# A change to a kernel

A Trainium2 kernel in Tile for eight cores. Each change is traced through the code before it is run; then its result is given, and at the end why.

## The inputs

From the reference program:

~~~python
kernel_name = 'mk_adaln_d1_jaxref_r4_66d669'
~~~

The reference program's inputs, by name, type and shape, before any split over the cores:

~~~text
L0_attn_hidden_states: bfloat16 [16, 512, 256]
L0_attn_Wq: bfloat16 [256, 256]
L0_attn_bq: bfloat16 [256]
L0_attn_Wk: bfloat16 [256, 256]
L0_attn_bk: bfloat16 [256]
L0_attn_Wv: bfloat16 [256, 256]
L0_attn_bv: bfloat16 [256]
L0_attn_dist_emb: bfloat16 [511, 16]
L0_attn_Wo: bfloat16 [256, 256]
L0_attn_bo: bfloat16 [256]
L0_attn_ln_gamma: bfloat16 [256]
L0_attn_ln_beta: bfloat16 [256]
L0_ffn_w_router: bfloat16 [8, 256]
L0_ffn_b_router: bfloat16 [8]
L0_ffn_w_experts: bfloat16 [8, 256, 256]
L0_ffn_b_experts: bfloat16 [8, 256]
L0_c: bfloat16 [16, 256]
L0_wmod: bfloat16 [256, 1536]
~~~

## The kernel

This version passes the check below. Parts that the changes do not touch are left out, as marked.

~~~python
from contextlib import ExitStack
import concourse.bass as bass
from concourse import mybir
from concourse.kernels.custom_comms.mesh import tile_mesh_allgather_device
BF = mybir.dt.bfloat16
F32 = mybir.dt.float32
ALU = mybir.AluOpType
ACTF = mybir.ActivationFunctionType
AX = mybir.AxisListType
ET = mybir.EngineType
EXP_SHIFT = -20.0
ZLO, ZHI = 1e-30, 1e30
def input_shard_spec():
    c = ("core_a", "core_b", "hbm")
    return {"L0_attn_hidden_states": (c, None, None), "L0_c": (c, None)}
def ap_of(base, offset, dims):
    return bass.AP(tensor=base.tensor, offset=base.offset + offset, ap=[list(base.ap[0])] + dims)
class Kern:
    def __init__(self, tc, ins, es):
        self.tc, self.nc, self.ins, self.es = tc, tc.nc, ins, es
        self.big = es.enter_context(tc.sbuf_pool(name="big", bufs=1))
        self.cst = es.enter_context(tc.sbuf_pool(name="cst", bufs=1))
        self.dr = es.enter_context(tc.tile_pool(name="dr", bufs=1, space=bass.MemoryType.DRAM))
        self.ps, self.nS = None, 3
    def open_ps(self, name, nS):
        if self.ps is not None:
            self.psc.__exit__(None, None, None)
        self.psc = self.tc.psum_pool(name=name, bufs=1, reuse_waits="tile") if name else None
        self.ps = self.psc.__enter__() if name else None
        self.nS = nS
    def S(self, shape=None, dt=F32):
        return self.ps.tile(shape or [128, 2, 512], dt, tag="S", bufs=self.nS, name="S")
    def B(self, shape=None, dt=F32):
        return self.ps.tile(shape or [128, 512], dt, tag="B", bufs=6, name="B")
    def W(self, shape=None, dt=F32):
        return self.ps.tile(shape or [128, 512], dt, tag="W", bufs=1, name="W")
    def copy(self, eng, out, in_):
        nc = self.nc
        if eng == "a":
            nc.scalar.activation(out=out, in_=in_, func=ACTF.Copy)
        elif eng == "v":
            nc.vector.tensor_copy(out=out, in_=in_)
        else:
            nc.gpsimd.tensor_copy(out=out, in_=in_)
    def bias_copy(self, eng, out, in_, bias):
        nc = self.nc
        if eng == "a":
            nc.scalar.activation(out=out, in_=in_, func=ACTF.Identity, bias=bias, scale=1.0)
        else:
            nc.vector.tensor_scalar(out=out, in0=in_, scalar1=bias, scalar2=None, op0=ALU.add)
    def setup(self):
# ... lines 52 to 55 left out
        ident = cst.tile([128, 128], BF, name="ident")
# ... lines 57 to 59 left out
        self.ident = ident
        idf = cst.tile([128, 128], F32, name="idf")
        nc.gpsimd.tensor_copy(out=idf[:], in_=ident[:])
        self.idf = idf
        x = early.tile([128, 8, 256], BF, name="x")
# ... lines 65 to 67 left out
        c4 = early.tile([4, 128], BF, name="c4")
        nc.scalar.dma_start(out=c4[:], in_=g("c").rearrange("b (k p) -> (b k) p", p=128))
        wmod = early.tile([128, 2, 1536], BF, name="wmod")
# ... lines 71 to 75 left out
        for n, q in (("Wk", nc.scalar), ("Wq", nc.sync), ("Wv", nc.sync)):
            wr[n] = early.tile([128, 2, 256], BF, name="w" + n)
        wload = lambda n, q: q.dma_start(out=wr[n][:], in_=g("attn_" + n).rearrange("(k p) f -> p k f", p=128))
        wload("Wk", nc.sync)
        E_sb = early.tile([128, 4, 16], BF, name="E_sb")
        nc.vector.memset(E_sb[:], 0.0)
        brow = early.tile([32, 4, 32], BF, name="brow")
# ... lines 83 to 91 left out
        rows = cst.tile([128, 3, 256], BF, name="rows")
# ... lines 93 to 98 left out
        gam = cst.tile([128, 2, 256], BF, name="gam")
        nc.sync.dma_start(out=gam[:, 0, :], in_=g("attn_ln_gamma").partition_broadcast(128))
        nc.sync.dma_start(out=gam[:, 1, :], in_=g("attn_ln_beta").partition_broadcast(128))
        self.Wo = cst.tile([128, 2, 256], BF, name="Wo")
        nc.sync.dma_start(out=self.Wo[:], in_=g("attn_Wo").rearrange("(k p) f -> p k f", p=128))
        self.bexp = cst.tile([128, 256], BF, name="bexp")
        nc.vector.memset(self.bexp[:], 0.0)
        nc.sync.dma_start(out=self.bexp[0:8, :], in_=g("ffn_b_experts"))
        wro = early.tile([8, 256], BF, name="wro")
        nc.sync.dma_start(out=wro[:], in_=g("ffn_w_router"))
        ones = cst.tile([128, 128], BF, name="ones")
# ... lines 110 to 112 left out
        self.zer = cst.tile([128, 272], BF, name="zer")
        nc.vector.memset(self.zer[:], 0.0)
        st = early.tile([128, 8, 6], F32, name="st")
        mv = early.tile([128, 8, 2], F32, name="mv")
        rs = early.tile([128, 8], F32, name="rs")
        nb = early.tile([128, 8], F32, name="nb")
        xn = early.tile([128, 8, 256], F32, name="xn")
        def ln_a(b):
            o = slice(4 * b, 4 * b + 4)
            for t in range(4 * b, 4 * b + 4):
                nc.vector.bn_stats(out=st[:, t, :], in_=x[:, t, :])
            for t in range(4 * b, 4 * b + 4):
                nc.vector.bn_aggr(out=mv[:, t, :], in_=st[:, t, :])
            self.rstd(rs[:, o], mv[:, o, 1], 1e-5)
        def ln_b(b):
            o = slice(4 * b, 4 * b + 4)
            nc.vector.scalar_tensor_tensor(out=nb[:, o], in0=mv[:, o, 0], scalar=-1.0, in1=rs[:, o], op0=ALU.mult, op1=ALU.mult)
            for t in range(4 * b, 4 * b + 4):
                if t % 2:
                    nc.scalar.activation(out=xn[:, t, :], in_=x[:, t, :], func=ACTF.Identity, scale=rs[:, t : t + 1], bias=nb[:, t : t + 1])
                else:
                    nc.vector.tensor_scalar(out=xn[:, t, :], in0=x[:, t, :], scalar1=mv[:, t, 0:1], scalar2=rs[:, t : t + 1],
                                            op0=ALU.subtract, op1=ALU.mult)
# ... lines 136 to 138 left out
        e1 = early.tile([128, 2, 2], F32, name="e1")
# ... lines 140 to 142 left out
        sT = early.tile([128, 2, 2], BF, name="sT")
        nc.vector.tensor_tensor(out=sT[:], in0=cpv, in1=e1[:], op=ALU.mult)
        modT = cst.tile([128, 12, 2], F32, name="modT")
        self.modT = modT
        def mod(lo, hi, one):
            mp = self.ps.tile([128, 12, 2], F32, tag="C", bufs=1, name="mp")
            for et in range(lo, hi):
                for k in range(2):
                    mm(mp[:, et, :], lhsT=wmod[:, k, et * 128 : (et + 1) * 128], rhs=sT[:, k, :], start=(k == 0), stop=(k == 1))
            nc.vector.tensor_copy(out=modT[:, lo:hi], in_=mp[:, lo:hi])
            nc.vector.tensor_scalar(out=modT[:, one : one + 2, :], in0=modT[:, one : one + 2, :], scalar1=1.0, scalar2=None, op0=ALU.add)
# ... lines 154 to 158 left out
        for n, eng in (("Wk", nc.vector), ("Wq", nc.gpsimd)):
            wp[n] = early.tile([128, 2, 16, 2, 16], BF, name="p" + n)
            for k in range(2):
                eng.tensor_copy(out=wp[n][:, k], in_=wr[n][:, k].rearrange("p (h d) -> p h d", h=16).unsqueeze(2).to_broadcast([128, 16, 2, 16]))
        e4 = early.tile([128, 4, 4, 2, 16], BF, name="e4")
# ... lines 164 to 166 left out
        biasT = early.tile([128, 13], F32, name="biasT")
# ... lines 168 to 170 left out
        Tf = cst.tile([128, 1024], BF, name="Tf")
        T = cst.tile([128, 1024], BF, name="T")
        hm = early.tile([128, 1], F32, name="hmask")
        nc.vector.tensor_scalar(out=hm[:], in0=biasT[:, 8:9], scalar1=-1.0, scalar2=1.0, op0=ALU.mult, op1=ALU.add)
        self.Tf, self.T = Tf, T
        hT = cst.tile([128, 2, 1024], BF, name="hT")
        self.hT = hT
        self.qP = cst.tile([128, 4, 2, 512], BF, name="qP")
        self.kP = cst.tile([128, 4, 2, 512], BF, name="kP")
        def do_hT(b):
            for k in range(2):
                tp = self.B()
                for j in range(4):
                    nc.tensor.transpose(tp[:, j * 128 : (j + 1) * 128], xn[:, 4 * b + j, k * 128 : (k + 1) * 128], idf[:])
                o = hT[:, k, 512 * b : 512 * b + 512]
                if k == 0:
                    nc.vector.tensor_scalar(out=o, in0=tp[:], scalar1=modT[:, 2 + k, b : b + 1],
                                            scalar2=modT[:, k, b : b + 1], op0=ALU.mult, op1=ALU.add)
                else:
                    nc.scalar.activation(out=o, in_=tp[:], func=ACTF.Identity, scale=modT[:, 2 + k, b : b + 1],
                                         bias=modT[:, k, b : b + 1])
        def proj(n, b, h2):
            for hq in (2 * h2, 2 * h2 + 1):
                p = self.B()
                for k in range(2):
                    mm(p[:], lhsT=wp[n][:, k, 4 * hq : 4 * hq + 4].rearrange("p g s d -> p (g s d)"),
                       rhs=hT[:, k, 512 * b : 512 * b + 512], start=(k == 0), stop=(k == 1))
                if n == "Wk":
                    hi = early.tile([128, 512], BF, tag="hi", bufs=3, name="hi")
                    nc.scalar.activation(out=hi[:], in_=p[:], func=ACTF.Identity, scale=biasT[:, 8:9], bias=biasT[:, 9 + hq : 10 + hq])
                    nc.vector.scalar_tensor_tensor(out=self.kP[:, hq, b, :], in0=p[:], scalar=biasT[:, 4 + hq : 5 + hq],
                                                   in1=hi[:], op0=ALU.add, op1=ALU.subtract)
                else:
                    self.bias_copy("av"[hq % 2], self.qP[:, hq, b, :], p[:], biasT[:, hq : hq + 1])
        do_hT(0)
# ... lines 206 to 209 left out
        for c in range(4):
            nc.tensor.transpose(pt[:, c * 128 : (c + 1) * 128], e4[:, c].rearrange("p r s d -> p (r s d)"), ident[:])
        nc.vector.tensor_copy(out=Tf[:, 0:256], in_=pt[:, 255:511])
        nc.vector.tensor_copy(out=Tf[:, 256:767], in_=pt[:, 0:511])
        nc.gpsimd.tensor_copy(out=Tf[:, 767:1023], in_=Tf[:, 766:767].to_broadcast([128, 256]))
        proj("Wk", 0, 1)
        do_hT(1)
        proj("Wq", 0, 0)
        proj("Wq", 0, 1)
        nc.gpsimd.tensor_scalar(out=T[:, 0:1023], in0=ap_of(Tf[:], 1022, [[-1, 1023]]), scalar1=hm[:], scalar2=None, op0=ALU.mult)
        proj("Wq", 1, 0)
        proj("Wq", 1, 1)
        Qd = self.early1.tile([128, 32, 4, 32], BF, name="Qd")
        self.Qd = Qd
        n = 0
        for r in range(4):
            for gg in range(4):
                o = Qd[32 * r : 32 * r + 32].rearrange("p (q g b) j m -> p g q (b j) m", q=4, g=4)[:, gg]
                i = self.qP[32 * gg : 32 * gg + 32].rearrange("p q b (j r m) -> p r q (b j) m", j=4, r=4)[:, r]
                self.copy("vpvvavpvvapvavpv"[n], o, i)
                n += 1
        proj("Wk", 1, 0)
        proj("Wk", 1, 1)
        self.V = cst.tile([128, 8, 16, 17], BF, name="V")
        nc.gpsimd.memset(self.V[:, :, :, 16:17], 1.0)
        for t2 in range(0, 8, 2):
            p = self.B([128, 2, 256])
            for tt in range(2):
                t = t2 + tt
                for k in range(2):
                    mm(p[:, tt, :], lhsT=hT[:, k, 128 * t : 128 * t + 128], rhs=wr["Wv"][:, k, :], start=(k == 0), stop=False)
                mm(p[:, tt, :], lhsT=ones[:], rhs=rows[:, 0, :], start=False, stop=True)
            self.copy("va"[t2 // 2 % 2], self.V[:, t2 : t2 + 2, :, 0:16], p[:].rearrange("p t (h d) -> p t h d", h=16))
        sel = cst.tile([128, 8, 128], BF, name="sel")
        nc.gpsimd.memset(sel[:], 1.0)
# ... lines 245 to 248 left out
        wrT = cst.tile([128, 2, 8], BF, name="wrT")
        for k in range(2):
            nc.tensor.transpose(wt[:, k * 8 : k * 8 + 8], wro[:, k * 128 : (k + 1) * 128], ident[0:8, 0:8])
        nc.vector.tensor_copy(out=wrT[:], in_=wt[:, 0:16].rearrange("p (k e) -> p k e", k=2))
        self.wrT = wrT
        mod(6, 10, 8)
        sB = early.tile([128, 2, 2, 128], BF, name="sB")
        nc.gpsimd.tensor_copy(out=sB[:], in_=sT[:].unsqueeze(3).to_broadcast([128, 2, 2, 128]))
        self.GG = cst.tile([128, 2, 3, 256], BF, name="GG")
        sg = cst.tile([128, 2, 256], BF, name="sg")
        for b in range(2):
            gp = self.B([128, 2, 256])
            for q, c0 in enumerate((512, 1280)):
                for k in range(2):
                    mm(gp[:, q, :], lhsT=sB[:, k, b, :], rhs=wmod[:, k, c0 : c0 + 256], start=(k == 0), stop=(k == 1))
            nc.scalar.activation(out=self.GG[:, b, 0:3:2, :], in_=gp[:], func=ACTF.Copy)
        def rest():
            P = nc.gpsimd
            for b in range(2):
                G = self.GG[:, b, 0:3:2, :]
                P.tensor_scalar(out=sg[:], in0=G, scalar1=0.0, scalar2=0.5, op0=ALU.is_ge, op1=ALU.subtract)
                yield
                P.tensor_tensor(out=G, in0=G, in1=sg[:], op=ALU.mult)
                yield
                P.tensor_scalar(out=G, in0=G, scalar1=0.125, scalar2=4.0, op0=ALU.max, op1=ALU.mult)
                yield
                P.tensor_tensor(out=G, in0=G, in1=sg[:], op=ALU.mult)
                yield
                for q in (1, 0):
                    P.tensor_tensor(out=self.GG[:, b, q, :], in0=self.GG[:, b, 0, :], in1=gam[:, q, :], op=ALU.mult)
                    yield
        return rest()
    def d_tile(self, m, gp, eng):
        nc = self.nc
        d = self.S()
        for c in (0, 1, -1, 2, -2, 3, -3):
            n = 4 - abs(c)
            j0 = max(0, c)
            i0 = j0 - c
            for lp in range(2):
                r = 2 * gp + lp
                l0 = 32 * r + m
                v0 = 511 - l0 - 128 * c
                nc.tensor.matmul(ap_of(d[:, lp, :], i0 * 128 + j0 * 32, [[160, n], [1, 32]]),
                                 lhsT=self.T[32 * r : 32 * r + 32, v0 : v0 + 128],
                                 rhs=ap_of(self.Qd[32 * r : 32 * r + 32], j0 * 32 + m, [[32, n], [128, 2], [256, 16]]), start=True, stop=True)
        l0 = 64 * gp + m
        dv = d[:].rearrange("p a (ij b h) -> p b a ij h", b=2, h=16)
        for b in range(2):
            self.copy(eng, ap_of(self.relq[b][:], l0, [[32, 2], [128, 16], [2048, 16]]), dv[:, b])
    def k_unit(self, u, eng):
        nc = self.nc
        b, hq, i, gp = u
        y0 = 0 if i < 2 else 128
        N = 383 if i == 0 else 511
        w0 = 384 - 128 * i + y0
        ks = self.wk.tile([128, 2, 640], BF, tag="ks" + eng, bufs=3, name="ks")
        s = self.S()
        for gg in range(2):
            r = 2 * gp + gg
            nc.tensor.matmul(s[:, gg, 0:N], lhsT=self.kP[32 * r : 32 * r + 32, hq, b, 128 * i : 128 * i + 128],
                             rhs=self.Tf[32 * r : 32 * r + 32, w0 : w0 + N], start=True, stop=True)
        self.copy(eng, ks[:, :, y0 : y0 + N], s[:, :, 0:N])
        if (b, hq) not in self.kds:
            self.kds[b, hq] = self.dr.tile([128, 4, 4, 640], BF, tag="kd%d_%d" % (b, hq), name="kd")
        return u, ks
    def k_half(self, u, gg, ks):
        b, hq, i, gp = u
        y0 = 0 if i < 2 else 128
        N = 383 if i == 0 else 511
        w0 = 384 - 128 * i + y0
        r = 2 * gp + gg
        s = self.W()
        self.nc.tensor.matmul(s[:, 0:N], lhsT=self.kP[32 * r : 32 * r + 32, hq, b, 128 * i : 128 * i + 128],
                              rhs=self.Tf[32 * r : 32 * r + 32, w0 : w0 + N], start=True, stop=True)
        self.copy("v", ks[:, gg, y0 : y0 + N], s[:, 0:N])
    def k_fill(self, u, ks):
        i = u[2]
        if i == 0:
            self.copy("p", ks[:, :, 383:639], ks[:, :, 382:383].to_broadcast([128, 2, 256]))
        elif i == 1:
            self.copy("p", ks[:, :, 511:639], ks[:, :, 510:511].to_broadcast([128, 2, 128]))
        else:
            self.copy("p", ks[:, :, 0:128], ks[:, :, 511:639])
    def k_write(self, u, ks):
        b, hq, i, gp = u
        self.nc.sync.dma_start(out=self.kds[b, hq][:, 2 * gp : 2 * gp + 2, i, 0:639], in_=ks[:, :, 0:639])
    def acc(self, b, hq, i):
        src = self.kds[b, hq][:]
        skew = bass.AP(tensor=src.tensor, offset=src.offset + 640 * i + 127, ap=[[10239, 128], [2560, 4], [1, 512]])
        self.nc.gpsimd.dma_start(out=self.relq[b][:, 4 * hq : 4 * hq + 4, i, :], in_=skew, accum_op=ALU.add)
    def s_qk(self, us):
        ss = []
        for b, hq, i, gp in us:
            for gg in range(2):
                r = 2 * gp + gg
                s = self.ps.tile([128, 512], F32, tag="S1", bufs=6, name="S")
                self.nc.tensor.matmul(s[:], lhsT=self.kP[32 * r : 32 * r + 32, hq, b, 128 * i : 128 * i + 128],
                                      rhs=self.qP[32 * r : 32 * r + 32, hq, b, :], start=True, stop=False)
                ss.append(s)
        return ss[0:2], ss[2:4]
    def s_unit(self, u, s):
        nc = self.nc
        b, hq, i, gp = u
        pr = self.wk3.tile([128, 2, 512], BF, tag="pr", bufs=4, name="pr")
        for gg in range(2):
            nc.tensor.matmul(s[gg][:], lhsT=self.ident[:], rhs=self.relq[b][:, 4 * hq + 2 * gp + gg, i, :], start=False, stop=True)
        for gg in range(2):
            nc.scalar.activation(out=pr[:, gg, :], in_=s[gg][:], func=ACTF.Exp, scale=0.25, bias=EXP_SHIFT)
        return pr
    def pv(self, u, pr, C):
        nc = self.nc
        b, hq, i, gp = u
        h0 = 4 * hq + 2 * gp
        for gg in range(2):
            for lt in range(4):
                nc.tensor.matmul(C[:, lt, 2 * gp + gg, :], lhsT=pr[:, gg, 128 * lt : 128 * lt + 128],
                                 rhs=self.V[:, 4 * b + i, h0 + gg, :], start=False,
                                 stop=(i == 3 and gp == 1 and gg == 1 and lt == 3))
    def new_C(self):
        C = self.ps.tile([128, 4, 4, 17], F32, tag="C", bufs=1, name="C")
        self.nc.tensor.matmul(C[:].rearrange("p a b c -> p (a b c)"), lhsT=self.zer[:, 0:128], rhs=self.zer[:], start=True, stop=False)
        return C
    def fin(self, b, hq, C):
        nc = self.nc
        z = self.Z[:, b, hq]
        nc.vector.tensor_copy(out=z, in_=C[:, :, :, 16])
        rec = self.rec
        nc.vector.reciprocal(out=rec[:], in_=z)
        o = self.ctxn[:, b, :, hq * 64 : hq * 64 + 64].rearrange("p l (g d) -> p l g d", g=4)
        nc.vector.tensor_tensor(out=o, in0=C[:, :, :, 0:16], in1=rec[:].unsqueeze(3).to_broadcast([128, 4, 4, 16]), op=ALU.mult)
    def rstd(self, out, var, eps):
        nc = self.nc
        nc.vector.tensor_scalar(out=out, in0=var, scalar1=eps, scalar2=None, op0=ALU.add)
        nc.scalar.activation(out=out, in_=out, func=ACTF.Ln)
        nc.scalar.activation(out=out, in_=out, func=ACTF.Exp, scale=-0.5)
    def wt_steps(self, pool):
        nc = self.nc
        n = 0
        for e2 in range(0, 8, 4):
            we = self.we
            nc.sync.dma_start(out=we[:], in_=self.ins["L0_ffn_w_experts"][e2 : e2 + 4].rearrange("e (o p) d -> p e o d", p=128))
            for k in range(2):
                for h in range(2):
                    yield
                for h in range(2):
                    w = self.S([128, 2, 2, 128], BF)
                    for e in range(2):
                        for o in range(2):
                            nc.tensor.transpose(w[:, e, o, :], we[:, 2 * h + e, o, 128 * k : 128 * k + 128], self.ident[:])
                    self.copy("va"[n % 2], self.WT[:, k, e2 + 2 * h : e2 + 2 * h + 2, :], w[:].rearrange("p e o c -> p e (o c)"))
                    n += 1
                    yield
    def tail_pre(self, b, late):
        nc = self.nc
        xr = late.tile([128, 4, 256], BF, tag="xr", bufs=1, name="xr")
        nc.sync.dma_start(out=xr[:], in_=self.ins["L0_attn_hidden_states"][b].rearrange("(t p) e -> p t e", p=128))
        mT = late.tile([128, 512], BF, name="mT%d" % b)
        nc.gpsimd.memset(mT[:], 0.0)
        yield 0, 2
        xg = late.tile([128, 4, 256], F32, name="xg%d" % b)
        for h in range(2):
            o = slice(2 * h, 2 * h + 2)
            nc.gpsimd.tensor_tensor(out=xg[:, o, :], in0=xr[:, o, :], in1=self.GG[:, b, 1, :].unsqueeze(1).to_broadcast([128, 2, 256]), op=ALU.add)
        self.pre[b] = xg, mT
        yield 0, 0
    def tail(self, b, h, last, late, res):
        nc = self.nc
        V, A, G = nc.vector, nc.scalar, nc.gpsimd
        mm = nc.tensor.matmul
        P = (lambda shape, dt=F32: self.ps.tile(shape, dt, tag="B%d" % h, bufs=2, name="B")) if last else self.W
        xg, mT = self.pre[b]
        sx = "%d" % h
        tl = lambda shape, dt, name, **kw: late.tile(shape, dt, name=name + sx, **kw)
        t0 = 2 * h
        def lock():
            while not last and self.wbusy:
                yield None
            self.wbusy = True
        tok = slice(256 * h, 256 * h + 256)
        cT = tl([128, 2, 2, 128], BF, "cT")
# ... lines 430 to 437 left out
        for t in range(2):
            for k in range(2):
                nc.tensor.transpose(cp[:, k, t, :], self.ctxn[:, b, t0 + t, 128 * k : 128 * k + 128], self.ident[:])
        yield 0, 1
        self.copy("a" if last else "v", cT[:], cp[:])
        self.wbusy = False
        yield 0.33, 1
        yield from lock()
        hp = P([128, 2, 256])
        for t in range(2):
            tk = slice(512 * b + 128 * (t0 + t), 512 * b + 128 * (t0 + t) + 128)
            for k in range(2):
                mm(hp[:, t, 128 * k : 128 * k + 128], lhsT=self.hT[:, k, tk], rhs=self.ident[:], start=(k == 0 and t == 0), stop=False)
            mm(hp[:, t, :], lhsT=self.ones[:], rhs=self.rows[:, 1, :], start=False, stop=False)
        for t in range(2):
# ... lines 453 to 494 left out
        for k in range(2):
            s1, s2 = self.modT[:, 8 + k, b : b + 1], self.modT[:, 6 + k, b : b + 1]
            V.tensor_scalar(out=h2F[:, k, :], in0=tp[:, k, :], scalar1=s1, scalar2=s2, op0=ALU.mult, op1=ALU.add)
            if last:
                A.activation(out=h2T[:, k, :], in_=tp[:, k, :], func=ACTF.Identity, scale=s1, bias=s2)
            else:
                if k:
                    self.wbusy = False
                yield 0.45, 0
        if not last:
            V.tensor_copy(out=h2T[:], in_=h2F[:])
            yield 0.33, 0
        V.tensor_tensor(out=h2L[:], in0=h2F[:], in1=h2T[:], op=ALU.subtract)
        yield 0.6, 1
        yield from lock()
        lp = P([128, 2, 8])
        for t in range(2):
            for k in range(4):
                mm(lp[:, t, :], lhsT=(h2T, h2L)[k // 2][:, k % 2, 128 * t : 128 * t + 128], rhs=self.wrT[:, k % 2, :], start=(k == 0 and t == 0), stop=False)
            mm(lp[:, t, :], lhsT=self.ones[:], rhs=self.rows[:, 2, 0:8], start=False, stop=(t == 1))
        yield 0, 1
        lg = tl([128, 2, 8], F32, "lg")
        self.copy("v", lg[:], lp[:])
        self.wbusy = False
        m8 = tl([128, 2, 8], F32, "m8")
# ... lines 520 to 524 left out
        def mask_rows():
            yield from lock()
            kp = P([8, 256], BF)
            for t in range(2):
                nc.tensor.transpose(kp[:, 128 * t : 128 * t + 128], mk[:, t, :], self.ident[:])
            yield 0, 1
            self.copy("a" if last else "v", mT[0:8, tok], kp[:])
            self.wbusy = False
        if not last:
            yield from mask_rows()
        mB = tl([128, 8, 256], BF, "mB")
        def hmask(e):
            hm = tl([128, 2, 256], BF, "hm", bufs=8)
            V.tensor_tensor(out=hm[:], in0=h2T[:], in1=mB[:, e, :].unsqueeze(1).to_broadcast([128, 2, 256]), op=ALU.mult)
            return hm
        if last:
            hms = []
            for eq in range(4):
                mb = P([128, 2, 256])
                for i in range(2):
                    for t in range(2):
                        mm(mb[:, i, 128 * t : 128 * t + 128], lhsT=mk[:, t, 2 * eq + i : 2 * eq + i + 1].to_broadcast([128, 128]), rhs=self.ident[:],
                           start=(i == 0 and t == 0), stop=(i == 1 and t == 1))
                self.copy("a", mB[:, 2 * eq : 2 * eq + 2, :], mb[:])
                for e in range(2 * eq, 2 * eq + 2):
                    hms.append(hmask(e))
            yield from mask_rows()
            res[b, h] = hms, x1
        else:
            md = self.dr.tile([8, 256], BF, name="md" + sx)
            nc.sync.dma_start(out=md[:], in_=mT[0:8, tok])
            yield 0.2, 3
            m0 = md[:]
            nc.sync.dma_start(out=mB[:], in_=bass.AP(tensor=m0.tensor, offset=m0.offset, ap=[[0, 128], [256, 8], [1, 256]]))
            yield 0, 3
            hms = []
# ... lines 561 to 565 left out
    def ffn(self, b, h, ts, late, r, eng):
# ... lines 567 to 569 left out
        y = self.ps.tile([128, n, 256], F32, tag="Y", bufs=4, name="y")
        mT = self.pre[b][1]
        for i, t in enumerate(ts):
            nc.tensor.matmul(y[:, i, :], lhsT=mT[:, 256 * h + 128 * t : 256 * h + 128 * t + 128], rhs=self.bexp[:], start=(i == 0), stop=False)
        for e in range(8):
            for i, t in enumerate(ts):
                for k in range(2):
                    nc.tensor.matmul(y[:, i, :], lhsT=hms[e][:, k, 128 * t : 128 * t + 128], rhs=self.WT[:, k, e, :], start=False,
                                     stop=(e == 7 and k == 1 and i == n - 1))
        ob = late.tile([128, 256 * n + 2], BF, name="ob%d%d%d" % (b, h, ts[0]))
        o1 = late.tile([128, 2, 256], F32, tag="o1", bufs=2, name="o1")
        nc.vector.tensor_tensor(out=o1[:, 0:n, :], in0=y[:], in1=self.GG[:, b, 2, :].unsqueeze(1).to_broadcast([128, n, 256]), op=ALU.mult)
        eng.tensor_tensor(out=ob[:, 0 : 256 * n].rearrange("p (t e) -> p t e", t=n), in0=o1[:, 0:n, :], in1=x1[:, ts[0] : ts[0] + n, :], op=ALU.add)
        return ob
    def z_check(self, late):
        nc = self.nc
        Z = self.Z[:].rearrange("p a b c d -> p (a b c d)")
        ok = late.tile([128, 2, 128], F32, name="zok")
        self.bad = late.tile([128, 2], BF, name="zbad")
        lo = late.tile([128, 1], F32, name="zlo")
        nc.vector.tensor_scalar(out=ok[:, 0, :], in0=Z, scalar1=ZLO, scalar2=None, op0=ALU.is_ge)
        nc.vector.scalar_tensor_tensor(out=ok[:, 1, :], in0=Z, scalar=ZHI, in1=ok[:, 0, :], op0=ALU.is_le, op1=ALU.mult)
        nc.vector.tensor_reduce(out=lo[:], in_=ok[:, 1, :], axis=AX.X, op=ALU.min)
        nc.vector.tensor_scalar(out=self.bad[:], in0=lo[:].to_broadcast([128, 2]), scalar1=-1.0, scalar2=1.0, op0=ALU.mult, op1=ALU.add)
    def build(self, outdst):
        tc, nc = self.tc, self.nc
        self.Z = self.cst.tile([128, 2, 4, 4, 4], F32, name="Z")
        self.WT = self.cst.tile([128, 2, 8, 256], BF, name="WT")
        self.ctxn = self.cst.tile([128, 2, 4, 256], BF, name="ctxn")
        units = [(b, hq, i, gp) for b in range(2) for hq in range(4) for i in range(4) for gp in range(2)]
        r1 = tc.sbuf_pool(name="r1", bufs=1, side="right")
        p1 = r1.__enter__()
        e1 = tc.sbuf_pool(name="early1", bufs=1, side="right")
        self.early1 = e1.__enter__()
        self.we = self.early1.tile([128, 4, 2, 256], BF, name="we")
        manual = tc.manual_schedule(engines={ET.PE, ET.Activation, ET.DVE, ET.SP, ET.Pool})
        manual.__enter__()
        self.open_ps("ps0", 3)
        with tc.sbuf_pool(name="early", bufs=1) as early:
            self.early = early
            rest = self.setup()
        wt = self.wt_steps(self.early1)
        wk = tc.sbuf_pool(name="wk", bufs=1, side="right")
        self.wk = wk.__enter__()
        r0 = tc.sbuf_pool(name="r0", bufs=1, reuse_waits="tile")
        p0 = r0.__enter__()
        self.relq = [p0.tile([128, 16, 4, 512], BF, name="relq0"), p1.tile([128, 16, 4, 512], BF, name="relq1")]
        LR, LP = 8, 2
        NK, KP = 50, 2
        self.kds, prs = {}, {}
        kq = iter(range(64))
        pend = []
        def k_next(eng):
            n = next(kq, None)
            if n is not None:
                pend.append(self.k_unit(units[n], eng))
        def k_flush():
            while pend:
                kk = pend.pop(0)
                self.k_fill(*kk)
                self.k_write(*kk)
        self.open_ps("ps1", 4)
        nd = nk = 0
        for gp in range(2):
            for m in range(32):
                self.d_tile(m, gp, "avava"[nd % 5])
                if nd * NK // 64 != (nd + 1) * NK // 64:
                    k_next("va"[nk % 2])
                    k_flush()
                    nk += 1
                if nd % 3 == 1:
                    next(wt, None)
                if nd % 4 == 3:
                    next(rest, None)
                nd += 1
        for _ in wt:
            pass
        seq = [(b, hq, i) for b in range(2) for hq in range(4) for i in range(4)]
        for n in range(KP):
            k_next("va"[n % 2])
        for n in range(5):
            self.acc(*seq[n])
        k_flush()
        for n in range(5, LR):
            self.acc(*seq[n])
        wk.__exit__(None, None, None)
        e1.__exit__(None, None, None)
        self.open_ps("ps2", 3)
        wk3 = tc.sbuf_pool(name="wk3", bufs=1, side="right", reuse_waits="tile")
        self.wk3 = wk3.__enter__()
        self.rec = self.wk3.tile([128, 4, 4], F32, name="rec")
        wk2 = tc.sbuf_pool(name="wk2", bufs=1, side="right", reuse_waits="tile")
        self.wk2 = wk2.__enter__()
        state = {"bg": []}
        res, self.pre, self.wbusy = {}, {}, False
        def do_pv(n):
            b, hq, i, gp = units[n]
            if i == 0 and gp == 0:
                state["C"] = self.new_C()
            self.pv(units[n], prs.pop(n), state["C"])
            if i == 3 and gp == 1:
                self.fin(b, hq, state["C"])
                if hq == 3 and b == 0:
                    r0.__exit__(None, None, None)
                    state["lt"] = tc.sbuf_pool(name="late", bufs=1, reuse_waits="tile")
                    state["late"] = late = state["lt"].__enter__()
                    def pre():
                        yield from self.tail_pre(0, late)
                        state["bg"] += [[self.tail(0, h, False, late, res), 0] for h in range(2)]
                        yield 0, 12
                        yield from self.tail_pre(1, late)
                    state["bg"].append([pre(), 0])
        def k_bg():
            for m in kq:
                u = units[m]
                ks = self.wk2.tile([128, 2, 640], BF, tag="ks", bufs=3, name="ks")
                for gg in range(2):
                    self.k_half(u, gg, ks)
                    yield
                self.k_fill(u, ks)
                if u[:2] not in self.kds:
                    self.kds[u[:2]] = self.dr.tile([128, 4, 4, 640], BF, tag="kd%d_%d" % u[:2], name="kd")
                self.k_write(u, ks)
        kb = k_bg()
        def bg_step(n, budget):
            for g in list(state["bg"]):
                while budget > 0 and g[1] <= n:
                    r = next(g[0], self)
                    if r is self:
                        state["bg"].remove(g)
                        break
                    if r is None:
                        break
                    budget -= r[0]
                    g[1] = n + r[1]
                    if r[1]:
                        break
        ss = self.s_qk(units[0:2])
        for n, u in enumerate(units):
            if n % 2 == 0 and n // 2 + LR < 32:
                self.acc(*seq[n // 2 + LR])
            prs[n] = self.s_unit(u, ss[n % 2])
            if n >= LP:
                do_pv(n - LP)
            if n % 2 and n < 63:
                ss = self.s_qk(units[n + 1 : n + 3])
            if n >= 8:
                next(kb, None)
            if n >= 32:
                bg_step(n, 0.9)
        for n in range(64 - LP, 64):
            do_pv(n)
        manual.__exit__(None, None, None)
        wk2.__exit__(None, None, None)
        wk3.__exit__(None, None, None)
        r1.__exit__(None, None, None)
        lt1 = tc.sbuf_pool(name="late1", bufs=1, side="right", reuse_waits="tile")
        late1 = lt1.__enter__()
        n = 64
        while state["bg"]:
            bg_step(n, 1)
            n += 1
        self.open_ps("ps3", 0)
        out = outdst(late1)
        next(out)
        with tc.high_priority(-4000):
            for h in range(2):
                out.send((0, h, 0, 2, self.ffn(0, h, (0, 1), late1, res[0, h], nc.gpsimd)))
            self.z_check(late1)
        for h in range(2):
            for _ in self.tail(1, h, True, late1, res):
                pass
            flags = self.emit(h, late1, out, res)
        out.close()
        redo = self.z_flag(flags, late1)
        self.open_ps(None, 0)
        state["lt"].__exit__(None, None, None)
        lt1.__exit__(None, None, None)
        with tc.If(redo):
            self.redo(outdst)
    def emit(self, h, late, out, res):
        if h == 0:
            return out.send((1, 0, 0, 2, self.ffn(1, 0, (0, 1), late, res[1, 0], self.nc.vector)))
        for t in range(2):
            ob = self.ffn(1, 1, (t,), late, res[1, 1], self.nc.vector)
            if t == 1:
                self.nc.gpsimd.tensor_copy(out=ob[:, 256:258], in_=self.bad[:])
            flags = out.send((1, 1, t, 1, ob))
        return flags
    def z_flag(self, flags, late):
        nc = self.nc
        fl = late.tile([128, 1], BF, name="fl")
        fi = late.tile([1, 1], mybir.dt.int32, name="fi")
        one = late.tile([128, 1], BF, name="one")
        nc.vector.memset(one[:], 1.0)
        nc.vector.tensor_reduce(out=fl[:], in_=flags, axis=AX.X, op=ALU.max)
        fp = self.ps.tile([1, 1], F32, tag="Y", bufs=4, name="fp")
        nc.tensor.matmul(fp[:], lhsT=fl[:], rhs=one[:], start=True, stop=True)
        nc.vector.tensor_copy(out=fi[:], in_=fp[:])
        return nc.values_load(fi[0:1, 0:1])
    def redo(self, outdst):
        tc, nc = self.tc, self.nc
        with tc.sbuf_pool(name="safe", bufs=1) as sp:
# ... lines 773 to 778 left out
            self.bad = sp.tile([128, 2], BF, name="nobad")
            nc.vector.memset(self.bad[:], 0.0)
            out = outdst(sp)
            next(out)
            res = {}
            for b in range(2):
                for _ in self.tail_pre(b, sp):
                    pass
                for h in range(2):
                    for _ in self.tail(b, h, True, sp, res):
                        pass
                    if b == 0:
                        out.send((0, h, 0, 2, self.ffn(0, h, (0, 1), sp, res[0, h], nc.vector)))
                    else:
                        self.emit(h, sp, out, res)
            out.close()
            self.open_ps(None, 0)
    def skewed(self, lhs, tab, w0, sp, nm):
        nc = self.nc
        ps = self.S()
        pf = ps[:].rearrange("p a b -> p (a b)")
        for c0, c1 in ((0, 512), (512, 639)):
            nc.tensor.matmul(pf[:, c0:c1], lhsT=lhs, rhs=tab[:, w0 + c0 : w0 + c1], start=True, stop=True)
        full = sp.tile([128, 640], BF, tag="full", bufs=3, name="full")
        self.copy("a", full[:, 0:639], pf[:, 0:639])
        fd = self.dr.tile([128, 640], BF, tag="fd", bufs=4, name="fd")
        nc.sync.dma_start(out=fd[:, 0:639], in_=full[:, 0:639])
        src = fd[:]
        o = sp.tile([128, 512], BF, tag=nm, bufs=8, name=nm)
        nc.sync.dma_start(out=o[:], in_=bass.AP(tensor=src.tensor, offset=src.offset + 127, ap=[[639, 128], [1, 512]]))
        return o
    def safe_head(self, b, hq, g, sp):
        nc = self.nc
        mm = nc.tensor.matmul
        rows = slice(32 * g, 32 * g + 32)
        q, k = self.qP[rows, hq, b, :], self.kP[rows, hq, b, :]
        blk = lambda x, i: x[:, 128 * i : 128 * i + 128]
        lk = [self.skewed(blk(k, i), self.Tf[rows, :], 384 - 128 * i, sp, "lks") for i in range(4)]
        lq = [self.skewed(blk(q, i), self.T[rows, :], 384 - 128 * i, sp, "lqs") for i in range(4)]
        h = 4 * hq + g
        for l in range(4):
            s = self.ps.tile([128, 512], F32, tag="X", bufs=2, name="sx")
            mm(s[:], lhsT=blk(q, l), rhs=k, start=True, stop=False)
            mm(s[:], lhsT=self.ident[:], rhs=lq[l][:], start=False, stop=False)
            for i in range(4):
                mm(blk(s, i), lhsT=blk(lk[i], l), rhs=self.ident[:], start=False, stop=(i == 3))
            m = sp.tile([128, 1], F32, tag="m", bufs=2, name="m")
            nc.vector.tensor_reduce(out=m[:], in_=s[:], axis=AX.X, op=ALU.max)
            nc.vector.tensor_scalar(out=m[:], in0=m[:], scalar1=-0.25, scalar2=None, op0=ALU.mult)
            p = sp.tile([128, 512], BF, tag="p", bufs=2, name="p")
# ... lines 829 to 832 left out
            pT = sp.tile([128, 4, 128], BF, tag="pT", bufs=2, name="pT")
            nc.vector.tensor_copy(out=pT[:], in_=pt[:])
            c = self.ps.tile([128, 17], F32, tag="C", bufs=1, name="cx")
            for i in range(4):
                mm(c[:], lhsT=pT[:, i, :], rhs=self.V[:, 4 * b + i, h, :], start=(i == 0), stop=(i == 3))
            rec = sp.tile([128, 1], F32, tag="rec", bufs=2, name="recx")
            nc.vector.reciprocal(out=rec[:], in_=c[:, 16:17])
            nc.vector.tensor_scalar(out=self.ctxn[:, b, l, 16 * h : 16 * h + 16], in0=c[:, 0:16], scalar1=rec[:], scalar2=None, op0=ALU.mult)
def kernel(tc, ins, outs):
    nc = tc.nc
    with ExitStack() as es:
        kn = Kern(tc, ins, es)
        def outdst(late):
            plan = ((0, 0, 0, 2), (0, 1, 0, 2), (1, 0, 0, 2), (1, 1, 0, 1), (1, 1, 1, 1))
            every = {k: late.tile([128, 8, 256 * k[3] + (2 if k == plan[4] else 0)], BF, name="every%d%d%d" % k[:3]) for k in plan}
# ... lines 848 to 859 left out
def dev_kernel(tc, ins, outs):
    nc = tc.nc
    with ExitStack() as es:
        kn = Kern(tc, ins, es)
        def outdst(late):
            for n in range(5):
                b, h, t0, nt, ob = yield
                t = 2 * h + t0
                nc.sync.dma_start(out=outs[0][b, 128 * t : 128 * (t + nt)].rearrange("(t p) e -> p t e", p=128), in_=ob[:, 0 : 256 * nt].rearrange("p (t e) -> p t e", t=nt))
            yield ob[:, 256:257]
        kn.build(outdst)
~~~

## The check

Each version is built for the chip and then run in the instruction-level simulator with its race detector on. The run must end, and the outputs must be finite and agree with the reference within bounds. A version can fail by a data race, a semaphore race, a deadlock, NaN or inf, wrong values, a read of memory that it has not written, or a refusal by the build. The simulator fills memory that was never written with NaN and refuses most reads of bytes that still belong to an earlier tile. Tile gives a tile its slot at its first write; tiles of one tag take their slots in the order in which the code first writes them, while other ready work may be reordered; a deadlock over slots is found when the kernel is built.

## Change 1, to the kernel above

~~~diff
--- before.py
+++ after.py
@@ -278,24 +278,33 @@
                     P.tensor_tensor(out=self.GG[:, b, q, :], in0=self.GG[:, b, 0, :], in1=gam[:, q, :], op=ALU.mult)
                     yield
         return rest()
-    def d_tile(self, m, gp, eng):
-        nc = self.nc
-        d = self.S()
+    def d_mm(self, dst, b, r, m):
         for c in (0, 1, -1, 2, -2, 3, -3):
             n = 4 - abs(c)
             j0 = max(0, c)
             i0 = j0 - c
-            for lp in range(2):
-                r = 2 * gp + lp
-                l0 = 32 * r + m
-                v0 = 511 - l0 - 128 * c
-                nc.tensor.matmul(ap_of(d[:, lp, :], i0 * 128 + j0 * 32, [[160, n], [1, 32]]),
-                                 lhsT=self.T[32 * r : 32 * r + 32, v0 : v0 + 128],
-                                 rhs=ap_of(self.Qd[32 * r : 32 * r + 32], j0 * 32 + m, [[32, n], [128, 2], [256, 16]]), start=True, stop=True)
-        l0 = 64 * gp + m
-        dv = d[:].rearrange("p a (ij b h) -> p b a ij h", b=2, h=16)
-        for b in range(2):
-            self.copy(eng, ap_of(self.relq[b][:], l0, [[32, 2], [128, 16], [2048, 16]]), dv[:, b])
+            for d, rr in zip(dst, r):
+                v0 = 511 - (32 * rr + m) - 128 * c
+                self.nc.tensor.matmul(ap_of(d, (4 * i0 + j0) * 16, [[80, n], [1, 16]]),
+                                      lhsT=self.T[32 * rr : 32 * rr + 32, v0 : v0 + 128],
+                                      rhs=ap_of(self.Qd[32 * rr : 32 * rr + 32], 128 * b + j0 * 32 + m, [[32, n], [256, 16]]), start=True, stop=True)
+    def d_tile(self, b, mp, gp, eng):
+        d = self.S()
+        for mi in range(2):
+            self.d_mm([d[:, lp, 256 * mi : 256 * mi + 256] for lp in range(2)], b, (2 * gp, 2 * gp + 1), 2 * mp + mi)
+        self.copy(eng, ap_of(self.relq[b][:], 64 * gp + 2 * mp, [[32, 2], [2048, 16], [128, 16], [1, 2]]),
+                  d[:].rearrange("p a (m ij h) -> p a h ij m", m=2, h=16))
+    def X(self):
+        self.nx += 1
+        t, n = (("X", 2), ("X", 2), ("W", 1))[self.nx % 3]
+        return self.ps.tile([128, 512], F32, tag=t, bufs=n, name=t)
+    def d_half(self, b, mp, gp, eng):
+        ds = [self.X() for lp in range(2)]
+        for mi in range(2):
+            self.d_mm([d[:, 256 * mi : 256 * mi + 256] for d in ds], b, (2 * gp, 2 * gp + 1), 2 * mp + mi)
+        for lp, d in enumerate(ds):
+            self.copy(eng[lp], ap_of(self.relq[b][:], 64 * gp + 32 * lp + 2 * mp, [[2048, 16], [128, 16], [1, 2]]),
+                      d[:].rearrange("p (m ij h) -> p h ij m", m=2, h=16))
     def k_unit(self, u, eng):
         nc = self.nc
         b, hq, i, gp = u
@@ -309,19 +318,22 @@
             nc.tensor.matmul(s[:, gg, 0:N], lhsT=self.kP[32 * r : 32 * r + 32, hq, b, 128 * i : 128 * i + 128],
                              rhs=self.Tf[32 * r : 32 * r + 32, w0 : w0 + N], start=True, stop=True)
         self.copy(eng, ks[:, :, y0 : y0 + N], s[:, :, 0:N])
-        if (b, hq) not in self.kds:
-            self.kds[b, hq] = self.dr.tile([128, 4, 4, 640], BF, tag="kd%d_%d" % (b, hq), name="kd")
         return u, ks
-    def k_half(self, u, gg, ks):
+    def k_bg(self, u, eng):
         b, hq, i, gp = u
         y0 = 0 if i < 2 else 128
         N = 383 if i == 0 else 511
         w0 = 384 - 128 * i + y0
-        r = 2 * gp + gg
-        s = self.W()
-        self.nc.tensor.matmul(s[:, 0:N], lhsT=self.kP[32 * r : 32 * r + 32, hq, b, 128 * i : 128 * i + 128],
-                              rhs=self.Tf[32 * r : 32 * r + 32, w0 : w0 + N], start=True, stop=True)
-        self.copy("v", ks[:, gg, y0 : y0 + N], s[:, 0:N])
+        ks = self.wk2.tile([128, 2, 640], BF, tag="ks", bufs=4, name="ks")
+        ss = [self.X() for gg in range(2)]
+        for gg in range(2):
+            r = 2 * gp + gg
+            self.nc.tensor.matmul(ss[gg][:, 0:N], lhsT=self.kP[32 * r : 32 * r + 32, hq, b, 128 * i : 128 * i + 128],
+                                  rhs=self.Tf[32 * r : 32 * r + 32, w0 : w0 + N], start=True, stop=True)
+        for gg in range(2):
+            self.copy(eng[gg], ks[:, gg, y0 : y0 + N], ss[gg][:, 0:N])
+        self.k_fill(u, ks)
+        self.k_write(u, ks)
     def k_fill(self, u, ks):
         i = u[2]
         if i == 0:
@@ -332,17 +344,26 @@
             self.copy("p", ks[:, :, 0:128], ks[:, :, 511:639])
     def k_write(self, u, ks):
         b, hq, i, gp = u
+        if (b, hq) not in self.kds:
+            self.kds[b, hq] = self.dr.tile([128, 4, 4, 640], BF, tag="kd%d_%d" % (b, hq), name="kd")
         self.nc.sync.dma_start(out=self.kds[b, hq][:, 2 * gp : 2 * gp + 2, i, 0:639], in_=ks[:, :, 0:639])
     def acc(self, b, hq, i):
         src = self.kds[b, hq][:]
         skew = bass.AP(tensor=src.tensor, offset=src.offset + 640 * i + 127, ap=[[10239, 128], [2560, 4], [1, 512]])
         self.nc.gpsimd.dma_start(out=self.relq[b][:, 4 * hq : 4 * hq + 4, i, :], in_=skew, accum_op=ALU.add)
-    def s_qk(self, us):
+    def s_qk(self, us, warm=0):
         ss = []
+        def Q():
+            self.nq += 1
+            t, n = ("X", 2) if us[0][0] and self.nq % 3 == 0 else ("Q", 4)
+            return self.ps.tile([128, 512], F32, tag=t, bufs=n, name="S")
         for b, hq, i, gp in us:
             for gg in range(2):
                 r = 2 * gp + gg
-                s = self.ps.tile([128, 512], F32, tag="S1", bufs=6, name="S")
+                s = Q()
+                if warm:
+                    warm -= 1
+                    self.nc.tensor.matmul(s[:], lhsT=self.ident[:], rhs=self.hT[:, 0, 0:512], start=True, stop=True)
                 self.nc.tensor.matmul(s[:], lhsT=self.kP[32 * r : 32 * r + 32, hq, b, 128 * i : 128 * i + 128],
                                       rhs=self.qP[32 * r : 32 * r + 32, hq, b, :], start=True, stop=False)
                 ss.append(s)
@@ -601,7 +622,6 @@
         p1 = r1.__enter__()
         e1 = tc.sbuf_pool(name="early1", bufs=1, side="right")
         self.early1 = e1.__enter__()
-        self.we = self.early1.tile([128, 4, 2, 256], BF, name="we")
         manual = tc.manual_schedule(engines={ET.PE, ET.Activation, ET.DVE, ET.SP, ET.Pool})
         manual.__enter__()
         self.open_ps("ps0", 3)
@@ -611,11 +631,14 @@
         wt = self.wt_steps(self.early1)
         wk = tc.sbuf_pool(name="wk", bufs=1, side="right")
         self.wk = wk.__enter__()
+        self.we = self.wk.tile([128, 4, 2, 256], BF, name="we")
         r0 = tc.sbuf_pool(name="r0", bufs=1, reuse_waits="tile")
         p0 = r0.__enter__()
         self.relq = [p0.tile([128, 16, 4, 512], BF, name="relq0"), p1.tile([128, 16, 4, 512], BF, name="relq1")]
-        LR, LP = 8, 2
-        NK, KP = 50, 2
+        LR, LP = 4, 2
+        WARM = [3, 3, 3, 3, 2, 2, 2, 2, 1, 1, 1, 1] + [0] * 20
+        NK, DP = 53, 5
+        self.nx = self.nq = 0
         self.kds, prs = {}, {}
         kq = iter(range(64))
         pend = []
@@ -630,30 +653,27 @@
                 self.k_write(*kk)
         self.open_ps("ps1", 4)
         nd = nk = 0
-        for gp in range(2):
-            for m in range(32):
-                self.d_tile(m, gp, "avava"[nd % 5])
-                if nd * NK // 64 != (nd + 1) * NK // 64:
+        for mp in range(16):
+            for gp in range(2):
+                self.d_tile(0, mp, gp, "avava"[nd % 5])
+                for _ in range((nd + 1) * NK // 32 - nd * NK // 32):
                     k_next("va"[nk % 2])
                     k_flush()
                     nk += 1
-                if nd % 3 == 1:
+                if nd % 2:
                     next(wt, None)
-                if nd % 4 == 3:
-                    next(rest, None)
                 nd += 1
         for _ in wt:
             pass
         seq = [(b, hq, i) for b in range(2) for hq in range(4) for i in range(4)]
-        for n in range(KP):
-            k_next("va"[n % 2])
-        for n in range(5):
-            self.acc(*seq[n])
-        k_flush()
-        for n in range(5, LR):
-            self.acc(*seq[n])
+        accs = iter(range(32))
+        for _ in range(LR):
+            self.acc(*seq[next(accs)])
+        for mp in range(DP):
+            for gp in range(2):
+                self.d_tile(1, mp, gp, "av"[gp])
+        halves = iter([(mp, gp) for mp in range(DP, 16) for gp in range(2)])
         wk.__exit__(None, None, None)
-        e1.__exit__(None, None, None)
         self.open_ps("ps2", 3)
         wk3 = tc.sbuf_pool(name="wk3", bufs=1, side="right", reuse_waits="tile")
         self.wk3 = wk3.__enter__()
@@ -679,18 +699,6 @@
                         yield 0, 12
                         yield from self.tail_pre(1, late)
                     state["bg"].append([pre(), 0])
-        def k_bg():
-            for m in kq:
-                u = units[m]
-                ks = self.wk2.tile([128, 2, 640], BF, tag="ks", bufs=3, name="ks")
-                for gg in range(2):
-                    self.k_half(u, gg, ks)
-                    yield
-                self.k_fill(u, ks)
-                if u[:2] not in self.kds:
-                    self.kds[u[:2]] = self.dr.tile([128, 4, 4, 640], BF, tag="kd%d_%d" % u[:2], name="kd")
-                self.k_write(u, ks)
-        kb = k_bg()
         def bg_step(n, budget):
             for g in list(state["bg"]):
                 while budget > 0 and g[1] <= n:
@@ -706,15 +714,23 @@
                         break
         ss = self.s_qk(units[0:2])
         for n, u in enumerate(units):
-            if n % 2 == 0 and n // 2 + LR < 32:
-                self.acc(*seq[n // 2 + LR])
+            if (n % 2 == 0 or 27 < n < 32) and (n > 27 or n < 24) and (na := next(accs, None)) is not None:
+                self.acc(*seq[na])
             prs[n] = self.s_unit(u, ss[n % 2])
             if n >= LP:
                 do_pv(n - LP)
+            if n < 14:
+                next(rest, None)
+            if 6 <= n < 32:
+                mg = next(halves, None)
+                if mg is not None:
+                    self.d_half(1, *mg, "vv")
+            if n % 2 and n >= 7:
+                m = next(kq, None)
+                if m is not None:
+                    self.k_bg(units[m], "aa" if m % 3 else "vv")
             if n % 2 and n < 63:
-                ss = self.s_qk(units[n + 1 : n + 3])
-            if n >= 8:
-                next(kb, None)
+                ss = self.s_qk(units[n + 1 : n + 3], WARM[n // 2])
             if n >= 32:
                 bg_step(n, 0.9)
         for n in range(64 - LP, 64):
@@ -722,6 +738,7 @@
         manual.__exit__(None, None, None)
         wk2.__exit__(None, None, None)
         wk3.__exit__(None, None, None)
+        e1.__exit__(None, None, None)
         r1.__exit__(None, None, None)
         lt1 = tc.sbuf_pool(name="late1", bufs=1, side="right", reuse_waits="tile")
         late1 = lt1.__enter__()
~~~

### Trace

1. The diff, hunk by hunk.
 - `d_tile` becomes `d_mm`, `d_tile(b, mp, gp, eng)`, `X`, `d_half`. It now handles one batch and two m per tile, using PSUM tags S, X, W.
 - `k_unit` loses the `kds` creation, and `k_write` gains it. `k_half` and the inner generator become the method `k_bg` on `wk2` tag `ks`, bufs 4.
 - `s_qk` gains `warm`, tag Q (4) and sometimes X (2), replacing S1 (6).
 - `we` moves from `early1` to `wk`. LR goes 8→4, NK 50→53, and `KP` becomes `DP` 5.
 - The first loop runs 16×2 trips for batch 0. Then come 4 accs and 10 tiles of batch 1.
 - `e1` closes only after `wk3`. The main loop gets new conditions for acc, `rest`, halves and `k_bg`.

2. `d_mm` indices. `Qd` is viewed as `(q g b) j m`, with strides j 32, b 128, g 256, q 1024, so h = 4q+g steps 256. The rhs offset `128 * b + j0*32 + m` with `[[32, n], [256, 16]]` walks j then h of one batch. The output starts at `(4*i0+j0)*16` and steps 80 = (4+1)·16, so i and j advance together. For c=1: i0=0, j0=1, n=3 gives ij 1, 6, 11. For c=-3: i0=3, j0=0 gives ij 12. The counts 4+3+3+2+2+1+1 = 16 cover every ij, each 16 wide, filling 256 columns. v0 = 511-(32rr+m)-128c equals the old value. Largest: m=r=0, c=-3 gives 895, with end 1023. Smallest: l=127, c=3 gives 0. T columns 0..1022 are written, so the access stays in written bytes.

3. Banks in `d_mm`. In `d_tile`, lp picks d[:, lp, :], and each is 512 fp32, one bank. mi picks 256 columns of it. Row groups 2gp and 2gp+1 go to different banks, and within one bank only one row group writes. `start=True` clears the bits of the whole bank, but no group adds later, and the data stay (the Trainium skill's PSUM page: bits, not data). `d_half` gives each lp its own tile, so the same holds.

4. Copies out. Is `relq` fully covered? l = 64gp+32lp+2mp+mi over 2·2·16·2 = 128 values, each once. The destination `[[32,2],[2048,16],[128,16],[1,2]]` is lp, h, ij, m. The source is `p a h ij m`, the same order and counts. `d_half` drops lp and adds 32·lp to the offset. All 128 columns of every (h, ij) are therefore written.

5. Is the operand of `d_tile` legal? It has four free dims besides the partition, in both source and destination, and none merge: lp 32 and m 1 stand apart. It goes to ACT and DVE by `"avava"`. The printed copies of the old kernel had three free dims. The Trainium skill's SBUF page describes an operand as a start address plus step/count pairs in a 4-D tensor layout, with the partition count separate, so four free dims fit that layout. The two-tensor form, named as 3-D, is not used here. A narrower limit specific to ACTIVATE is not stated, so this stays a residual risk.

6. PSUM space. ps1 has S with 4 × 2 banks = 8. ps2 has Q 4 + X 2 + W 1 + C 1 = 8. Non-last tails use W only. The total fits exactly.

7. The k units. (nd+1)·53//32 summed over 32 trips is 53, so units 0..52 are written, each flushed at once. `k_bg` runs at odd n≥7, so units 53..63 go at n=7..27. `k_write` creates the DRAM tile before use, with units of one (b,hq) sharing it. Accs: 4 up front (0..3). n=0,2..22 gives 4..15, n=28..31 gives 16..19, and n=32,34..54 gives 20..31, 32 in all. Acc 26 needs units 52 and 53. It is called at n=44, long after n=7. Each `kds[b, hq]` has all its writes in code before its first acc. The skew column is 127-p+c, between 0 and 638, all written.

8. Is each acc before its reader and after its base? `s_unit(n)` reads seq n//2. n=24 needs 12, done at n=16. n=31 needs 15, done at n=22. n=32 needs 16, done at n=28. n=62 needs 31, done at n=54. The batch 1 base is 5 mp up front plus 22 halves, one per n from 6 to 27, so the last half is at n=27 and the first batch 1 acc at n=28. These go through tracked tiles (`relq[1]`, `kds`), so Tile adds the waits. No accumulate meets an unfinished base.

9. Slots and deadlock. X() gives nx=1 X, 2 W, 3 X, 4 X, 5 W: pairs (X,W), (X,X), (W,X). The single W is copied out in the same call before the next pair asks for it. X likewise has two slots, with at most two tiles live. After n=27 no X() call remains. W goes to the tails from n≥32, and X goes to `Q()` for b=1 from the call at n=31. `s_qk` asks for four tiles while the previous four already have their exps in code. Four Q serve b=0, and b=1 needs at most three Q and two X. For these slots the PE waits on earlier ACT or DVE work.

10. Could Pool close a cycle? Under the manual order, acc on Pool waits for `kd` DMAs and earlier copies. `k_fill` at n waits for a copy at n, which waits for the PE after `s_unit(n)`, which needs an acc issued earlier on Pool. The n=28 acc waits for DVE at n=27, and DVE waits for PE work at n≤27, which needs accs only up to seq 13. Every edge points back in code order, so there is no cycle.

11. `warm`. `matmul(s[:], lhsT=self.ident[:], rhs=self.hT[:, 0, 0:512], start=True, stop=True)` writes the tile, then the qk matmul with `start=True` overwrites it. The first uses all rows, so it shares row group r with the second and is not a disjoint row tile. `hT` 0:512 comes from `do_hT(0)`. The values vanish, and nothing reads between.

12. Moved pools. `Qd` is read by `d_half` up to n=27, and `early1` is now open until after `wk3`. Exits run wk2, wk3, e1, r1, last opened first closed. `we` is created in `wk` before the first `next(wt)`. `wt` has 16 yields, met by 16 odd nd, and is drained before `wk` closes. First-phase right side: 8+4+15 KiB became 8+(15+4), unchanged. Second phase: 8+10+8 and a little, about 26 KiB, below that 27, though about 10 KiB above the old second phase beside `late`. The `late` total cannot be formed since tail lines are left out.

13. `rest`: 12 yields plus the end is 13 calls, and n<14 gives 14. GG is complete at n=12, and `tail_pre` first reads it after n≥33. The tiles `gam` and `sg` are in `cst`, still open.

14. Weighing. No certain fault appears. The riskiest new access is batch 1's base written during the loop and then accumulated into by DMA. It is closed by `if 6 <= n < 32` with 22 halves against the `n > 27` gate on acc. Residual risks are a build refusal, from four free dims on an ACT copy or from space beside `late`. The forecast is that the version passes.

Verdict before the run: it passes the check (chance of passing: 70 in 100).

### Result

The version passed the check.

## Why change 1 passed

A near version read memory that it had not written, or went out of bounds:

~~~text
concourse.bass_interp.WorkerFailure: Worker process crashed during simulation: 1 (exit code 1), 2 (exit code 1), 3 (exit code 1), 4 (exit code 1), 5 (exit code 1), 6 (exit code 1), 7 (exit code 1), 8 (exit code 1)
Worker 1 raised RuntimeError: Attempt to read data for sbuf tensor relq1_457 (id: 61) accessed memory that's partially uninitialized
(The other workers' errors are in this exception's `raised`, and on stderr.)
~~~

From that version to this one (the hunks that bear on the fault; 3 others are left out):

~~~diff
--- before.py
+++ after.py
@@ -635,5 +637,6 @@
         self.relq = [p0.tile([128, 16, 4, 512], BF, name="relq0"), p1.tile([128, 16, 4, 512], BF, name="relq1")]
         LR, LP = 4, 2
-        NK, DP = 50, 4
+        WARM = [3, 3, 3, 3, 2, 2, 2, 2, 1, 1, 1, 1] + [0] * 20
+        NK, DP = 53, 5
         self.nx = self.nq = 0
         self.kds, prs = {}, {}
@@ -714,19 +715,21 @@
         ss = self.s_qk(units[0:2])
         for n, u in enumerate(units):
-            if n % 2 == 0 and (na := next(accs, None)) is not None:
+            if (n % 2 == 0 or 27 < n < 32) and (n > 27 or n < 24) and (na := next(accs, None)) is not None:
                 self.acc(*seq[na])
             prs[n] = self.s_unit(u, ss[n % 2])
             if n >= LP:
                 do_pv(n - LP)
-            if 2 <= n < 32:
+            if n < 14:
+                next(rest, None)
+            if 6 <= n < 32:
                 mg = next(halves, None)
                 if mg is not None:
                     self.d_half(1, *mg, "vv")
-            if n % 2 and n >= 3:
+            if n % 2 and n >= 7:
                 m = next(kq, None)
                 if m is not None:
                     self.k_bg(units[m], "aa" if m % 3 else "vv")
             if n % 2 and n < 63:
-                ss = self.s_qk(units[n + 1 : n + 3])
+                ss = self.s_qk(units[n + 1 : n + 3], WARM[n // 2])
             if n >= 32:
                 bg_step(n, 0.9)
~~~

The easiest place to break is batch 1's accumulate. `acc` uses `accum_op=ALU.add`, so it reads `relq[1]`, and every column must be written first. With `DP` 5 the preamble covers mp 0 to 4. `halves` holds 11·2 = 22 items, one per trip under `if 6 <= n < 32`, so the last `d_half` falls at n=27.

Four accs run up front and n=0, 2, ..., 22 issue 4 to 15. `(n > 27 or n < 24)` holds back n=24 and 26, so `seq[16]`, the first with b=1, is issued at n=28.

The near version called `next(accs, None)` on every even n, which reaches `seq[16]` at n=24. With `DP` 4 it had 24 halves from n=2 to 25, and in a trip `acc` precedes `d_half`. Only 22 had been issued, so both of mp 15 were missing: columns `64 * gp + 32 * lp + 30` and the next one were unwritten. That fits "relq1_457 ... partially uninitialized".

The rule comes from code order and the message: Tile can make a read wait only for writes the code places before it. The older kernel was protected because its `d_tile` copies filled both batches before any `acc`.

On a chip. No chip run of this version is shown, and a pass in the simulator leaves that open.

The trace in hindsight. The forecast was right. Step 8 decided it: 22 halves ending at n=27 against batch 1's first acc at n=28, the same gate the near version lacked.

Step 13 is false in one number: "GG is complete at n=12". `rest` yields 6 times per batch, 12 in all, and its first call is at n=0, so the last write is issued at n=11; the read in `tail_pre` still comes later.

Step 5's "none merge" is false for the destination. There h (`[2048, 16]`) and ij (`[128, 16]`) merge, since 16·128 = 2048, which leaves three free dims. The source does keep four, so the doubt stood. Step 12's right-side sums also leave out `relq1`, 64 KiB in `r1`; both versions hold it, so the comparison stands.

The result settles step 5's doubt over four free dims on ACT and step 12's over space beside `late`, as far as build and simulator go. Step 9's use of W by the tails and step 12's space partly rested on left-out tail lines.

To carry over. When the writes that seed an accumulating DMA's destination move into the loop that issues the DMA, count the trip of the last seeding write and the trip of the first accumulate on that buffer, including their order within a trip.
